# A change to a kernel

A Trainium2 kernel in Tile for eight cores. Each change is traced through the code before it is run; then its result is given, and at the end why.

## The inputs

From the reference program:

~~~python
kernel_name = 'mk_vit_tower_d1_tok_img512_r4_0fbce1'
~~~

The reference program's inputs, by name, type and shape, before any split over the cores:

~~~text
x: bfloat16 [16, 128, 60, 108]
L0_tok_W: bfloat16 [128, 6272]
L0_tok_b: bfloat16 [128]
L0_attn_qkv_w: bfloat16 [384, 128]
L0_attn_qkv_b: bfloat16 [384]
L0_attn_out_w: bfloat16 [128, 128]
L0_attn_out_b: bfloat16 [128]
L0_ffn_ln1_g: bfloat16 [128]
L0_ffn_ln1_b: bfloat16 [128]
L0_ffn_Wq: bfloat16 [128, 128]
L0_ffn_bq: bfloat16 [128]
L0_ffn_Wk: bfloat16 [128, 128]
L0_ffn_bk: bfloat16 [128]
L0_ffn_Wv: bfloat16 [128, 128]
L0_ffn_bv: bfloat16 [128]
L0_ffn_Wo: bfloat16 [128, 128]
L0_ffn_bo: bfloat16 [128]
L0_ffn_gate_W: bfloat16 [128, 8]
L0_ffn_gate_b: bfloat16 [8]
L0_ffn_W1: bfloat16 [8, 128, 512]
L0_ffn_b1: bfloat16 [8, 512]
L0_ffn_W2: bfloat16 [8, 512, 128]
L0_ffn_b2: bfloat16 [8, 128]
~~~

## The kernel

This version passes the check below. Lines that stand in the diff are not repeated here, as marked.

~~~python
import numpy as np
import concourse.bass as bass
import concourse.tile as tile
from concourse import mybir
from concourse.masks import make_identity
F32 = mybir.dt.float32
BF16 = mybir.dt.bfloat16
F16 = mybir.dt.float16
ALU = mybir.AluOpType
ACTF = mybir.ActivationFunctionType
AX = mybir.AxisListType
T = 720
# ... lines 13 to 27 stand in the diff
    def __init__(self, tc, ins, outs):
        self.tc, self.nc, self.ins, self.outs = tc, tc.nc, ins, outs
    def setup(self):
        nc, ins, cp = self.nc, self.ins, self.const
        self.idf = cp.tile([128, 128], F32, name="idf")
        make_identity(nc, self.idf[:])
        self.idb = cp.tile([128, 128], BF16, name="idb")
        self.idh = cp.tile([128, 128], F16, name="idh")
        nc.vector.tensor_copy(self.idb[:], self.idf[:])
        nc.vector.tensor_copy(self.idh[:], self.idf[:])
        self.neghalf = cp.tile([128, NCH], F32, name="neghalf")
        nc.vector.memset(self.neghalf[:], -0.5)
        self.ones0 = cp.tile([128, 128], BF16, name="ones0")
        nc.vector.memset(self.ones0[:], 0.0)
        nc.vector.memset(self.ones0[0:1, :], 1.0)
        self.x_sb = [self.big.tile([128, 60, 108], BF16, name=f"x{b}") for b in range(2)]
        self.wraw = self.big.tile([128, 6272], BF16, name="wraw", tag="bigA0")
        W = ins["L0_tok_W"]
        for i in range(4):
            nc.sync.dma_start(out=self.wraw[:, i * 1568:(i + 1) * 1568], in_=W[:, i * 1568:(i + 1) * 1568])
        x = ins["x"]
        for b in range(2):
            nc.sync.dma_start(out=self.x_sb[b][:, 0:32, :], in_=x[b, :, 0:32, :])
            nc.sync.dma_start(out=self.x_sb[b][:, 32:60, :], in_=x[b, :, 32:60, :])
        rows = cp.tile([40, 128], BF16, name="rows")
        nc.vector.memset(rows[:], 0.0)
        q = nc.scalar
        q.dma_start(out=rows[32:33, :], in_=ins["L0_tok_b"][:].unsqueeze(0))
        q.dma_start(out=rows[33:35, :], in_=ins["L0_attn_qkv_b"][0:256].rearrange("(a p) -> a p", p=128))
        q.dma_start(out=rows[35:36, :], in_=ins["L0_ffn_bq"][:].unsqueeze(0))
        q.dma_start(out=rows[36:37, :], in_=ins["L0_ffn_ln1_g"][:].unsqueeze(0))
        q.dma_start(out=rows[37:38, :], in_=ins["L0_ffn_ln1_b"][:].unsqueeze(0))
        q.dma_start(out=rows[0:32, :], in_=ins["L0_ffn_b1"][:, :].rearrange("e (j p) -> (e j) p", p=128))
        brow = cp.tile([128, 5, 128], BF16, name="brow")
        nc.vector.memset(brow[:], 0.0)
        q.dma_start(out=brow[0:1, 0, :], in_=ins["L0_attn_qkv_b"][256:384].unsqueeze(0))
        q.dma_start(out=brow[0:1, 1, :], in_=ins["L0_attn_out_b"][:].unsqueeze(0))
        q.dma_start(out=brow[0:1, 2, :], in_=ins["L0_ffn_bv"][:].unsqueeze(0))
        q.dma_start(out=brow[0:1, 3, :], in_=ins["L0_ffn_bo"][:].unsqueeze(0))
        q.dma_start(out=brow[0:1, 4, 0:8], in_=ins["L0_ffn_gate_b"][:].unsqueeze(0))
        self.brow = brow
        qkvw = cp.tile([128, 4, 128], BF16, name="qkvw")
        q.dma_start(out=qkvw[:, 0:3, :], in_=ins["L0_attn_qkv_w"][:, :].rearrange("(a p) c -> p a c", p=128))
        q.dma_start(out=qkvw[:, 3, :], in_=ins["L0_attn_out_w"][:, :])
        w2 = cp.tile([128, 4, 128], BF16, name="w2nd")
        for i, n in enumerate(("Wq", "Wk", "Wv", "Wo")):
            q.dma_start(out=w2[:, i, :], in_=ins["L0_ffn_" + n][:, :])
        self.w2 = w2
        self.gateW = cp.tile([128, 8], BF16, name="gateW")
        q.dma_start(out=self.gateW[:], in_=ins["L0_ffn_gate_W"][:, :])
        self.b2p = cp.tile([128, 128], BF16, name="b2p")
        nc.vector.memset(self.b2p[:], 0.0)
        q.dma_start(out=self.b2p[0:8, :], in_=ins["L0_ffn_b2"][:, :])
        cosd, sind = _rope_tables()
        self.cos = cp.tile([128, T], F32, name="cos")
        self.sin = cp.tile([128, T], F32, name="sin")
        q.dma_start(out=self.cos[:], in_=nc.inline_tensor(cosd, name="rope_cos")[:, :])
        q.dma_start(out=self.sin[:], in_=nc.inline_tensor(sind, name="rope_sin")[:, :])
        self.hm = cp.tile([128, 8], F32, name="hm")
        q.dma_start(out=self.hm[:], in_=nc.inline_tensor(np.kron(np.eye(8), np.ones((16, 1))).astype(np.float32), name="head_mask")[:, :])
        self.W1 = cp.tile([128, 8, 512], BF16, name="W1")
        self.W2 = cp.tile([128, 8, 4, 128], BF16, name="W2")
        nc.sync.dma_start(out=self.W1[:], in_=ins["L0_ffn_W1"][:, :, :].rearrange("e p f -> p e f"))
        nc.sync.dma_start(out=self.W2[:], in_=ins["L0_ffn_W2"][:, :, :].rearrange("e (j p) d -> p e j d", p=128))
        ps = self.ms([128, 40], BF16)
        nc.tensor.transpose(ps[:, :], rows[:, :], self.idb[0:40, 0:40])
        self.cols = cp.tile([128, 40], F32, name="cols")
        nc.vector.tensor_copy(self.cols[:], ps[:])
        ps = self.ms([128, 4, 128], BF16)
        for i in range(4):
            nc.tensor.transpose(ps[:, i, :], qkvw[:, i, :], self.idb[:])
        wT = cp.tile([128, 6, 128], BF16, name="wT1")
        nc.vector.tensor_scalar(wT[:, 0, :], ps[:, 0, :], 0.25, None, ALU.mult)
        nc.vector.tensor_copy(wT[:, 1:4, :], ps[:, 1:4, :])
        rI = cp.tile([128, 128], BF16, name="rI")
        def rot(dst, src):
            d = dst.rearrange("p (g r f) -> p g r f", r=2, f=4)
            s = src.rearrange("p (g r f) -> p g r f", r=2, f=4)
            nc.vector.tensor_scalar(d[:, :, 0, :], s[:, :, 1, :], -1.0, None, ALU.mult)
            nc.vector.tensor_copy(d[:, :, 1, :], s[:, :, 0, :])
        rot(wT[:, 4, :], wT[:, 0, :])
        rot(wT[:, 5, :], wT[:, 1, :])
        rot(rI[:, :], self.idb[:, :])
        self.wT1 = wT
        qb = cp.tile([128, 2], BF16, name="qb16")
        nc.vector.tensor_scalar(qb[:, 0:1], self.cols[:, 33:34], 0.25, None, ALU.mult)
        nc.vector.tensor_copy(qb[:, 1:2], self.cols[:, 34:35])
        ps = self.ms([128, 2], F32)
        nc.tensor.matmul(ps[:, :], lhsT=rI[:, :], rhs=qb[:, :], start=True, stop=True)
# ... lines 117 to 127 stand in the diff
        wr = self.big.tile([128, 49, 128], BF16, name="wr", tag="bigA1")
        self.wT = self.big.tile([128, 49, 128], BF16, name="wTok")
        v = self.wraw[:].rearrange("p (c k) -> p k c", k=49)
        for i in range(4):
            eng = nc.scalar.copy if i % 2 == 0 else nc.vector.tensor_copy
            eng(wr[:, :, i * 32:(i + 1) * 32], v[:, :, i * 32:(i + 1) * 32])
        for g in range(7):
            ps = self.ms([128, 7, 128], BF16)
            for i in range(7):
                nc.tensor.transpose(ps[:, i, :], wr[:, g * 7 + i, :], self.idb[:])
            eng = nc.scalar.copy if g % 2 == 0 else nc.vector.tensor_copy
# ... lines 139 to 151 stand in the diff
                hi = min(10 * hf + 9, (62 - kh) // 3)
                wl = 1 if kw < 3 else 0
                wh = min(35, (110 - kw) // 3)
                nh, nw = hi - lo + 1, wh - wl + 1
                r0, c0 = 3 * lo + kh - 3, 3 * wl + kw - 3
# ... lines 157 to 305 stand in the diff
        for c in range(NCH):
            n = CH[c]
            nc.tensor.matmul(lg[0:n, c, :], lhsT=tT[:, c * 128:c * 128 + n], rhs=self.gateW[:], start=(c == 0), stop=False, skip_group_check=True)
            nc.tensor.matmul(lg[0:n, c, :], lhsT=self.ones0[:, 0:n], rhs=self.brow[:, 4, 0:8], start=False, stop=True, skip_group_check=True)
        ls = self.work.tile([128, NCH, 8], F32, name="ls", tag="ls")
        nc.vector.memset(ls[:], 0.0)
        nc.vector.tensor_copy(ls[:, 0:5, :], lg[:, 0:5, :])
        nc.vector.tensor_copy(ls[0:80, 5, :], lg[0:80, 5, :])
        mx = self.work.tile([128, NCH], F32, name="mx", tag="mx")
        nc.vector.tensor_reduce(mx[:], ls[:], axis=AX.X, op=ALU.max)
        d = self.work.tile([128, NCH, 8], F32, name="gd", tag="gd")
        nc.vector.tensor_tensor(out=d[:], in0=ls[:], in1=mx[:].unsqueeze(2).to_broadcast([128, NCH, 8]), op=ALU.subtract)
        ex = self.work.tile([128, NCH, 8], F32, name="ex", tag="ex")
        nc.scalar.activation(ex[:], d[:], ACTF.Exp)
        gs = self.work.tile([128, NCH], F32, name="gs", tag="gs")
        nc.vector.tensor_reduce(gs[:], ex[:], axis=AX.X, op=ALU.add)
        gw = self.work.tile([128, NCH], F32, name="gw", tag="gw")
        nc.vector.reciprocal(gw[:], gs[:])
        oh = self.work.tile([128, NCH, 8], F32, name="oh", tag="oh")
        nc.vector.tensor_scalar(oh[:], d[:], 0.0, None, ALU.is_ge)
        m = self.one.tile([128, NCH, 8], F32, name="m", tag=f"m{b}")
        nc.vector.tensor_tensor(out=m[:], in0=oh[:], in1=gw[:].unsqueeze(2).to_broadcast([128, NCH, 8]), op=ALU.mult)
        mp = self.mpad[b]
        nc.vector.tensor_copy(mp[:, :, 0:8], m[:])
        pt = self.ms([128, T], F16)
        for c in range(NCH):
            n = CH[c]
            nc.tensor.transpose(pt[:, c * 128:c * 128 + n], mp[0:n, c, :], self.idh[0:n, 0:n])
        mT = self.work.tile([128, T], F16, name="mT", tag="mT")
        nc.vector.tensor_copy(mT[:], pt[:])
        acc = self.one.tile([128, NCH, 128], F32, name="acc", tag=f"acc{b}")
        for g in range(2):
            nch = 4 if g == 0 else 2
            ps = self.ms([128, 4, 128], F32)
            for i in range(nch):
                c = g * 4 + i
                n = CH[c]
                nc.tensor.matmul(ps[0:n, i, :], lhsT=mT[:, c * 128:c * 128 + n], rhs=self.b2p[:], start=(i == 0), stop=True, skip_group_check=True)
            if g == 0:
                nc.vector.tensor_tensor(out=acc[:, 0:4, :], in0=ps[:], in1=h1[:, 0:4, :], op=ALU.add)
            else:
                nc.vector.tensor_tensor(out=acc[:, 4, :], in0=ps[:, 0, :], in1=h1[:, 4, :], op=ALU.add)
                nc.vector.tensor_tensor(out=acc[0:80, 5, :], in0=ps[0:80, 1, :], in1=h1[0:80, 5, :], op=ALU.add)
        return m, acc
# ... lines 350 to 356 stand in the diff
                    nc.tensor.matmul(sc[:, hf, 0:360], lhsT=self.W1[:, e, j * 128:(j + 1) * 128], rhs=tT[:, hf * 360:hf * 360 + 360], start=True, stop=True)
                hid = self.epool.tile([128, T], BF16, name="hid", tag="hid")
                nc.scalar.activation(hid[:].rearrange("p (a b) -> p a b", a=2), sc[:, :, 0:360], ACTF.Gelu_apprx_tanh,
                                     bias=self.cols[:, e * 4 + j:e * 4 + j + 1])
                for c in range(NCH):
                    n = CH[c]
                    nc.tensor.matmul(po[c // 4][0:n, c % 4, :], lhsT=hid[:, c * 128:c * 128 + n], rhs=self.W2[:, e, j, :],
                                     start=(j == 0 and c % 4 == 0), stop=(j == 3), skip_group_check=True)
            for c in range(NCH):
                n = CH[c]
                o = mine[0:n, c, :] if e == 7 else acc[0:n, c, :]
                nc.vector.scalar_tensor_tensor(o, po[c // 4][0:n, c % 4, :], m[0:n, c, e:e + 1], acc[0:n, c, :], ALU.mult, ALU.add)
    def gather(self, b, mine):
        nc, tc = self.nc, self.tc
        every = self.big.tile([128, 8, NCH * 128], BF16, name="every", tag=f"bigA{b}")
        with tc.collective(replica_groups=[list(range(8))], shared_outs=[every[:]], sems=1) as cc:
# ... lines 373 to 426 stand in the diff
~~~

## The check

Each version is built for the chip and then run in the instruction-level simulator with its race detector on. The run must end, and the outputs must be finite and agree with the reference within bounds. A version can fail by a data race, a semaphore race, a deadlock, NaN or inf, wrong values, a read of memory that it has not written, or a refusal by the build. The simulator fills memory that was never written with NaN and refuses most reads of bytes that still belong to an earlier tile. Tile gives a tile its slot at its first write; tiles of one tag take their slots in the order in which the code first writes them, while other ready work may be reordered; a deadlock over slots is found when the kernel is built. The race detector takes semaphore waits and drains, with what follows from them, as order. Queue order serves between TensorE's matmuls and transposes, except in the row-tile case below; on another engine it does not order a compute instruction's write after an earlier compute instruction's read, whatever the distance. It also counts as data races, when nothing orders them, two engines on one PSUM bank and 32-partition quadrant, reads included; two matmuls from different row tiles of one tiling mode into one bank and quadrant; and two Pool instructions in which different Q7 cores both read or both write the same 16 partitions, the cores being counted from each operand's start partition. A wait on an engine's compute instruction covers its earlier compute instructions. Most reads of SBUF or PSUM bytes last written under another tensor's name are refused, padding included.

## Change 1, to the kernel above

~~~diff
--- before.py
+++ after.py
@@ -13,15 +13,15 @@
 H = 8
 NCH = 6
 CH = [128, 128, 128, 128, 128, 80]
-QB = [(0, 256), (256, 256), (512, 208)]
+GQ = [(0, 256), (256, 256), (512, 208)]
 def input_shard_spec():
     return {"x": (("core_a", "core_b", "hbm"), None, None, None)}
 def _rope_tables():
     inv = (1.0 / 10000.0 ** (np.arange(0, 16, 2, dtype=np.float32) / np.float32(16))).astype(np.float32)
     pos = np.zeros(T, np.float32)
-    for c in range(5):
-        pos[c * 128:(c + 1) * 128] = np.arange(128) * 5 + c
-    pos[640:] = np.arange(640, 720)
+    for c in range(4):
+        pos[c * 128:(c + 1) * 128] = (c // 2) * 256 + np.arange(128) * 2 + c % 2
+    pos[512:] = np.arange(512, 720)
     ang = pos[None, :] * inv[:, None]
     return np.tile(np.cos(ang), (16, 1)).astype(np.float32), np.tile(np.sin(ang), (16, 1)).astype(np.float32)
 class Kern:
@@ -117,11 +117,12 @@
         self.qkb = cp.tile([128, 4], F32, name="qkb")
         nc.vector.tensor_copy(self.qkb[:, 0:2], qb[:, :])
         nc.vector.tensor_copy(self.qkb[:, 2:4], ps[:, :])
-        self.vA = [cp.tile([128, NCH, H, 17], F16, name=f"vA{b}") for b in range(2)]
+        self.vA = [[cp.tile([128, NCH, H, 17], F16, name=f"vA{b}{l}") for l in range(2)] for b in range(2)]
         self.mpad = [cp.tile([128, NCH, 128], F16, name=f"mpad{b}") for b in range(2)]
         self.mv = [[cp.tile([128, NCH, 2], F32, name=f"mv{b}{l}") for l in range(3)] for b in range(2)]
         for b in range(2):
-            nc.gpsimd.memset(self.vA[b][:], 1.0)
+            for l in range(2):
+                nc.gpsimd.memset(self.vA[b][l][:], 1.0)
             nc.gpsimd.memset(self.mpad[b][:], 0.0)
             for l in range(3):
                 nc.gpsimd.memset(self.mv[b][l][:], 1.0)
@@ -139,13 +140,32 @@
             eng(self.wT[:, g * 7:(g + 1) * 7, :], ps[:])
     def ms(self, shape, dt):
         return self.psm.tile(shape, dt, name="ms", tag="ms")
+    def tick(self, budget):
+        for ent in list(self.hi):
+            if ent[1] > 0:
+                ent[1] -= 1
+                continue
+            try:
+                ent[1] = next(ent[0])
+            except StopIteration:
+                self.hi.remove(ent)
+        while budget > 0 and self.lo:
+            try:
+                budget -= next(self.lo[0])
+            except StopIteration:
+                self.lo.pop(0)
+    def need(self, key, budget=0.8):
+        while key not in self.done:
+            assert self.hi or self.lo, key
+            self.tick(budget)
     def conv(self, b):
         nc = self.nc
-        h0T = self.work.tile([128, T], F32, name="h0T", tag="h0T")
-        perm = h0T[:, 0:640].rearrange("p (c t) -> p t c", c=5)
+        h0T = self.one.tile([128, T], F32, name="h0T", tag=f"h0T{b}")
+        self.h0T[b] = h0T
+        bias = self.cols[:, 32:33]
+        order = [24] + [k for k in range(49) if k != 24]
         for hf in range(2):
-            ps = self.ms([128, 10, 36], F32)
-            order = [24] + [k for k in range(49) if k != 24]
+            ps = self.psc.tile([128, 10, 36], F32, name="cv", tag="cv")
             for i, kk in enumerate(order):
                 kh, kw = divmod(kk, 7)
                 lo = max(10 * hf, 1 if kh < 3 else 0)
@@ -157,149 +177,191 @@
                 rhs = self.x_sb[b][:, r0:r0 + 3 * (nh - 1) + 1:3, c0:c0 + 3 * (nw - 1) + 1:3]
                 nc.tensor.matmul(ps[:, lo - 10 * hf:hi + 1 - 10 * hf, wl:wh + 1], lhsT=self.wT[:, kk, :], rhs=rhs,
                                  start=(i == 0), stop=(i == 48))
+                if i < 48:
+                    yield 0.153
             flat = ps[:].rearrange("p a b -> p (a b)")
-            bias = self.cols[:, 32:33]
+            def evac(dst, lo, hi, two):
+                i = flat[:, lo:hi]
+                if two:
+                    i = i.rearrange("p (t c) -> p t c", c=2)
+                nc.vector.tensor_scalar(dst, i, bias, None, ALU.add)
+            g1 = h0T[:, 256:512].rearrange("p (c t) -> p t c", c=2)
             if hf == 0:
-                nc.vector.tensor_scalar(perm[:, 0:72, :], flat.rearrange("p (t c) -> p t c", c=5), bias, None, ALU.add)
+                evac(h0T[:, 0:256].rearrange("p (c t) -> p t c", c=2), 0, 256, True)
+                self.done.add(("h0T", b, 0))
+                evac(g1[:, 0:52, :], 256, 360, True)
             else:
-                nc.vector.tensor_scalar(perm[:, 72:128, :], flat[:, 0:280].rearrange("p (t c) -> p t c", c=5), bias, None, ALU.add)
-                nc.vector.tensor_scalar(h0T[:, 640:720], flat[:, 280:360], bias, None, ALU.add)
-        h0 = self.one.tile([128, NCH, 128], F32, name="h0", tag=f"h0_{b}")
-        for g in range(2):
-            nch = 4 if g == 0 else 2
-            ps = self.ms([128, 4, 128], F32)
-            for i in range(nch):
-                c = g * 4 + i
-                nc.tensor.transpose(ps[0:CH[c], i, :], h0T[:, c * 128:c * 128 + CH[c]], self.idf[:])
-            if g == 0:
-                nc.vector.tensor_copy(h0[:, 0:4, :], ps[:])
+                evac(g1[:, 52:128, :], 0, 152, True)
+                evac(h0T[:, 512:720], 152, 360, False)
+                self.done.update({("h0T", b, 1), ("h0T", b, 2)})
+            yield 0.153
+    def front0(self, b, g):
+        nc = self.nc
+        while ("h0T", b, g) not in self.done:
+            yield 0
+        yield 0
+        ps = self.ms([128, 2, 128], F32)
+        for i in range(2):
+            c = 2 * g + i
+            nc.tensor.transpose(ps[0:CH[c], i, :], self.h0T[b][:, c * 128:c * 128 + CH[c]], self.idf[:])
+        h0 = self.h0[b]
+        if g < 2:
+            nc.vector.tensor_copy(h0[:, 2 * g:2 * g + 2, :], ps[:])
+        else:
+            nc.vector.tensor_copy(h0[:, 4, :], ps[:, 0, :])
+            nc.vector.tensor_copy(h0[0:80, 5, :], ps[0:80, 1, :])
+        yield from self.front(b, 0, g, h0)
+    def front(self, b, l, g, src):
+        nc = self.nc
+        mv = self.mv[b][l]
+        cs = [2 * g, 2 * g + 1]
+        q0, nq = GQ[g]
+        sl = slice(q0, q0 + nq)
+        st = self.work.tile([128, 2, 6], F32, name="bnst", tag="bnst")
+        for i, c in enumerate(cs):
+            nc.vector.bn_stats(st[0:CH[c], i, :], src[0:CH[c], c, :])
+            nc.vector.bn_aggr(mv[0:CH[c], c, :], st[0:CH[c], i, :])
+        ve = self.work.tile([128, 2], F32, name="ve", tag="ve")
+        nc.vector.tensor_scalar(ve[:], mv[:, 2 * g:2 * g + 2, 1], 1e-5, None, ALU.add)
+        rs = self.work.tile([128, 2], F32, name="rs", tag="rs")
+        nc.gpsimd.tensor_tensor(out=rs[:], in0=ve[:], in1=self.neghalf[:, 0:2], op=ALU.pow)
+        if l == 1:
+            a = self.x2[b]
+            aa = [a[:, c, :] for c in cs]
+        else:
+            a = self.work.tile([128, 2, 128], F16, name="a", tag="a")
+            aa = [a[:, i, :] for i in range(2)]
+        for i, c in enumerate(cs):
+            n = CH[c]
+            nc.vector.tensor_scalar(aa[i][0:n, :], src[0:n, c, :], mv[0:n, c, 0:1], rs[0:n, i:i + 1], ALU.subtract, ALU.mult)
+        yield 3
+        ps = self.ms([128, 256], F16)
+        for i, c in enumerate(cs):
+            n = CH[c]
+            nc.tensor.transpose(ps[:, i * 128:i * 128 + n], aa[i][0:n, :], self.idh[0:n, 0:n])
+        if l == 2:
+            aT = self.tT[b]
+            nc.vector.tensor_scalar(aT[:, sl], ps[:, 0:nq], self.cols[:, 36:37], self.cols[:, 37:38], ALU.mult, ALU.add)
+            self.done.add(("front", b, l, g))
+            return
+        aT = self.work.tile([128, 256], F16, name="aT", tag="aT")
+        nc.vector.tensor_copy(aT[:, 0:nq], ps[:, 0:nq])
+        yield 0
+        if l == 0:
+            yield from self.qk1(b, g, aT, sl, nq)
+        else:
+            yield from self.qk2(b, g, aT, sl, nq)
+        w, bi = (self.wT1[:, 2, :], 0) if l == 0 else (self.w2[:, 2, :], 2)
+        vA = self.vA[b][l]
+        ps = self.ms([128, 2, 128], F32)
+        for i, c in enumerate(cs):
+            n = CH[c]
+            nc.tensor.matmul(ps[0:n, i, :], lhsT=aT[:, i * 128:i * 128 + n], rhs=w, start=(i == 0), stop=False, skip_group_check=True)
+            nc.tensor.matmul(ps[0:n, i, :], lhsT=self.ones0[:, 0:n], rhs=self.brow[:, bi, :], start=False, stop=True, skip_group_check=True)
+        pv = ps[:].rearrange("p c (h d) -> p c h d", h=H)
+        if g < 2:
+            nc.vector.tensor_copy(vA[:, 2 * g:2 * g + 2, :, 0:16], pv)
+        else:
+            nc.vector.tensor_copy(vA[:, 4, :, 0:16], pv[:, 0])
+            nc.vector.tensor_copy(vA[0:80, 5, :, 0:16], pv[0:80, 1])
+        yield 1
+        self.done.add(("front", b, l, g))
+    def masks(self, b, l, k, sl, nq):
+        kM = self.kM[b][l]
+        for h in range(H):
+            if h < 6:
+                self.nc.vector.tensor_scalar(kM[:, h, sl], k[:, 0:nq], self.hm[:, h:h + 1], None, ALU.mult)
             else:
-                nc.vector.tensor_copy(h0[:, 4, :], ps[:, 0, :])
-                nc.vector.tensor_copy(h0[0:80, 5, :], ps[0:80, 1, :])
-        return h0
-    def ln(self, b, l, src, want_tok):
-        nc = self.nc
-        mv = self.mv[b][l]
-        st = self.work.tile([128, NCH, 6], F32, name="bnst", tag="bnst")
-        for c in range(NCH):
-            nc.vector.bn_stats(st[0:CH[c], c, :], src[0:CH[c], c, :])
-            nc.vector.bn_aggr(mv[0:CH[c], c, :], st[0:CH[c], c, :])
-        ve = self.work.tile([128, NCH], F32, name="ve", tag="ve")
-        nc.vector.tensor_scalar(ve[:], mv[:, :, 1], 1e-5, None, ALU.add)
-        rs = self.work.tile([128, NCH], F32, name="rs", tag="rs")
-        nc.gpsimd.tensor_tensor(out=rs[:], in0=ve[:], in1=self.neghalf[:], op=ALU.pow)
-        a = self.one.tile([128, NCH, 128], F16, name="a", tag=f"a{b}") if want_tok else self.work.tile([128, NCH, 128], F16, name="a", tag="a")
-        for c in range(NCH):
-            n = CH[c]
-            nc.vector.tensor_scalar(a[0:n, c, :], src[0:n, c, :], mv[0:n, c, 0:1], rs[0:n, c:c + 1], ALU.subtract, ALU.mult)
-        ps = self.ms([128, T], F16)
-        for c in range(NCH):
-            n = CH[c]
-            nc.tensor.transpose(ps[:, c * 128:c * 128 + n], a[0:n, c, :], self.idh[0:n, 0:n])
-        aT = self.work.tile([128, T], F16, name="aT", tag="aT")
-        if l == 2:
-            nc.vector.tensor_scalar(aT[:], ps[:], self.cols[:, 36:37], self.cols[:, 37:38], ALU.mult, ALU.add)
-        else:
-            nc.vector.tensor_copy(aT[:], ps[:])
-        return a, aT
-    def masks(self, b, k):
-        kM = self.one.tile([128, H, T], F16, name="kM", tag=f"kM{b}")
-        for h in range(H):
-            self.nc.vector.tensor_scalar(kM[:, h, :], k[:], self.hm[:, h:h + 1], None, ALU.mult)
-        return kM
-    def vproj(self, b, aT, w, bidx):
-        nc = self.nc
-        vA = self.vA[b]
-        for g in range(2):
-            nch = 4 if g == 0 else 2
-            ps = self.ms([128, 4, 128], F32)
-            for i in range(nch):
-                c = g * 4 + i
-                n = CH[c]
-                nc.tensor.matmul(ps[0:n, i, :], lhsT=aT[:, c * 128:c * 128 + n], rhs=w, start=(i == 0), stop=False, skip_group_check=True)
-                nc.tensor.matmul(ps[0:n, i, :], lhsT=self.ones0[:, 0:n], rhs=self.brow[:, bidx, :], start=False, stop=True, skip_group_check=True)
-            pv = ps[:].rearrange("p c (h d) -> p c h d", h=H)
-            if g == 0:
-                nc.vector.tensor_copy(vA[:, 0:4, :, 0:16], pv)
+                self.nc.gpsimd.tensor_scalar(kM[:, h, sl], k[:, 0:nq], self.hm[:, h:h + 1], 1.0, ALU.mult, ALU.mult)
+    def qk1(self, b, g, aT, sl, nq):
+        nc = self.nc
+        for qk in (1, 0):
+            p = self.ms([128, 2, 256], F32)
+            nc.tensor.matmul(p[:, 0, 0:nq], lhsT=self.wT1[:, qk, :], rhs=aT[:, 0:nq], start=True, stop=True, skip_group_check=True)
+            nc.tensor.matmul(p[:, 1, 0:nq], lhsT=self.wT1[:, 4 + qk, :], rhs=aT[:, 0:nq], start=False, stop=True, skip_group_check=True)
+            u = self.work.tile([128, 256], F32, name="ru", tag="ru")
+            w = self.work.tile([128, 256], F32, name="rw", tag="rw")
+            nc.vector.scalar_tensor_tensor(u[:, 0:nq], p[:, 0, 0:nq], self.qkb[:, qk:qk + 1], self.cos[:, sl], ALU.add, ALU.mult)
+            nc.vector.scalar_tensor_tensor(w[:, 0:nq], p[:, 1, 0:nq], self.qkb[:, 2 + qk:3 + qk], self.sin[:, sl], ALU.add, ALU.mult)
+            if qk == 0:
+                nc.gpsimd.tensor_tensor(out=self.q[b][0][:, sl], in0=u[:, 0:nq], in1=w[:, 0:nq], op=ALU.add)
             else:
-                nc.vector.tensor_copy(vA[:, 4, :, 0:16], pv[:, 0])
-                nc.vector.tensor_copy(vA[0:80, 5, :, 0:16], pv[0:80, 1])
-        return vA
-    def qkv1(self, b, aT):
-        nc = self.nc
-        outs = []
-        for qk in range(2):
-            r = self.one.tile([128, T], F16, name="qk1", tag=f"q{b}") if qk == 0 else self.work.tile([128, T], F16, name="qk1", tag="k")
-            for hf in range(2):
-                sl = slice(hf * 360, hf * 360 + 360)
-                p1 = self.ms([128, 360], F32)
-                nc.tensor.matmul(p1[:], lhsT=self.wT1[:, qk, :], rhs=aT[:, sl], start=True, stop=True)
-                p2 = self.ms([128, 360], F32)
-                nc.tensor.matmul(p2[:], lhsT=self.wT1[:, 4 + qk, :], rhs=aT[:, sl], start=True, stop=True)
-                u = self.work.tile([128, 360], F32, name="ru", tag="ru")
-                w = self.work.tile([128, 360], F32, name="rw", tag="rw")
-                nc.vector.scalar_tensor_tensor(u[:], p1[:], self.qkb[:, qk:qk + 1], self.cos[:, sl], ALU.add, ALU.mult)
-                nc.vector.scalar_tensor_tensor(w[:], p2[:], self.qkb[:, 2 + qk:3 + qk], self.sin[:, sl], ALU.add, ALU.mult)
-                nc.gpsimd.tensor_tensor(out=r[:, sl], in0=u[:], in1=w[:], op=ALU.add)
-            outs.append(r)
-        q, k = outs
-        return q, self.masks(b, k), self.vproj(b, aT, self.wT1[:, 2, :], 0)
-    def qkv2(self, b, aT):
-        nc = self.nc
-        q = self.one.tile([128, T], F16, name="q2", tag=f"q{b}")
-        k = self.work.tile([128, T], F16, name="k2", tag="k")
-        for hf in range(2):
-            sl = slice(hf * 360, hf * 360 + 360)
-            p1 = self.ms([128, 360], F32)
-            nc.tensor.matmul(p1[:], lhsT=self.w2[:, 0, :], rhs=aT[:, sl], start=True, stop=True)
-            nc.vector.tensor_scalar(q[:, sl], p1[:], self.cols[:, 35:36], 0.25, ALU.add, ALU.mult)
-            p2 = self.ms([128, 360], F32)
-            nc.tensor.matmul(p2[:], lhsT=self.w2[:, 1, :], rhs=aT[:, sl], start=True, stop=True)
-            nc.vector.tensor_copy(k[:, sl], p2[:])
-        return q, self.masks(b, k), self.vproj(b, aT, self.w2[:, 2, :], 2)
-    def attn(self, b, q, kM, vA, wo, bidx, res, dst):
-        nc = self.nc
-        for qb, (q0, nq) in enumerate(QB):
-            av = self.psa.tile([128, 2, H, 17], F32, name="av", tag="av")
-            nqc = [128, nq - 128]
+                k = self.work.tile([128, 256], F16, name="k", tag="k")
+                nc.vector.tensor_tensor(out=k[:, 0:nq], in0=u[:, 0:nq], in1=w[:, 0:nq], op=ALU.add)
+                self.masks(b, 0, k, sl, nq)
+            yield 0
+    def qk2(self, b, g, aT, sl, nq):
+        nc = self.nc
+        p = self.ms([128, 2, 256], F32)
+        nc.tensor.matmul(p[:, 0, 0:nq], lhsT=self.w2[:, 1, :], rhs=aT[:, 0:nq], start=True, stop=True, skip_group_check=True)
+        nc.tensor.matmul(p[:, 1, 0:nq], lhsT=self.w2[:, 0, :], rhs=aT[:, 0:nq], start=False, stop=True, skip_group_check=True)
+        k = self.work.tile([128, 256], F16, name="k", tag="k")
+        nc.vector.tensor_copy(k[:, 0:nq], p[:, 0, 0:nq])
+        self.masks(b, 1, k, sl, nq)
+        nc.vector.tensor_scalar(self.q[b][1][:, sl], p[:, 1, 0:nq], self.cols[:, 35:36], 0.25, ALU.add, ALU.mult)
+        yield 0
+    def attn(self, b, l):
+        nc = self.nc
+        q, kM, vA = self.q[b][l], self.kM[b][l], self.vA[b][l]
+        for g, (q0, nq) in enumerate(GQ):
+            self.need(("front", b, l, g))
+            av = [None]
             for kc in range(NCH):
+                self.need(("front", b, l, kc // 2))
                 n = CH[kc]
                 for hg in range(2):
                     sc = self.pss.tile([128, 2, 512], F32, name="sc", tag="sc")
                     for i in range(4):
-                        h = hg * 4 + i
-                        nc.tensor.matmul(sc[0:n, i // 2, (i % 2) * nq:(i % 2) * nq + nq], lhsT=kM[:, h, kc * 128:kc * 128 + n],
+                        nc.tensor.matmul(sc[0:n, i // 2, (i % 2) * nq:(i % 2) * nq + nq], lhsT=kM[:, hg * 4 + i, kc * 128:kc * 128 + n],
                                          rhs=q[:, q0:q0 + nq], start=(i % 2 == 0), stop=True, skip_group_check=True)
                     E = self.epool.tile([128, 2, 512], BF16, name="E", tag="E")
                     nc.scalar.activation(E[0:n, :, 0:2 * nq], sc[0:n, :, 0:2 * nq], ACTF.Exp)
-                    for i in range(4):
-                        h = hg * 4 + i
-                        for qc in range(2):
-                            o = (i % 2) * nq + qc * 128
-                            nc.tensor.matmul(av[0:nqc[qc], qc, h, :], lhsT=E[0:n, i // 2, o:o + nqc[qc]], rhs=vA[0:n, kc, h, :],
-                                             start=(kc == 0 and h == 0 and qc == 0), stop=(kc == NCH - 1), skip_group_check=True)
-            R = self.work.tile([128, 2, H], F32, name="R", tag="R")
-            at = self.work.tile([128, 2, 128], F16, name="at", tag="at")
-            groups = [(128, slice(0, 2))] if nq == 256 else [(128, slice(0, 1)), (80, slice(1, 2))]
-            for n, s in groups:
-                ns = s.stop - s.start
-                nc.vector.reciprocal(R[0:n, s, :], av[0:n, s, :, 16])
-                nc.vector.tensor_tensor(out=at[0:n, s, :].rearrange("p c (h d) -> p c h d", h=H), in0=av[0:n, s, :, 0:16],
-                                        in1=R[0:n, s, :].unsqueeze(3).to_broadcast([n, ns, H, 16]), op=ALU.mult)
-            pt = self.ms([128, 256], F16)
+                    self.pend.append(lambda E=E, kc=kc, hg=hg, g=g, nq=nq, av=av: self.av(b, l, g, nq, kc, hg, E, vA, av))
+                    if len(self.pend) > 2:
+                        self.pend.pop(0)()
+                    self.tick(self.budget)
+    def av(self, b, l, g, nq, kc, hg, E, vA, avl):
+        nc = self.nc
+        if avl[0] is None:
+            avl[0] = self.psa.tile([128, 2, H, 17], F32, name="av", tag="av")
+        av = avl[0]
+        n = CH[kc]
+        nqc = [128, nq - 128]
+        for i in range(4):
+            h = hg * 4 + i
             for qc in range(2):
-                nc.tensor.transpose(pt[:, qc * 128:qc * 128 + nqc[qc]], at[0:nqc[qc], qc, :], self.idh[0:nqc[qc], 0:nqc[qc]])
-            aT = self.work.tile([128, 256], F16, name="atT", tag="atT")
-            nc.vector.tensor_copy(aT[:, 0:nq], pt[:, 0:nq])
-            po = self.ms([128, 2, 128], F32)
-            for qc in range(2):
-                n = nqc[qc]
-                nc.tensor.matmul(po[0:n, qc, :], lhsT=aT[:, qc * 128:qc * 128 + n], rhs=wo, start=(qc == 0), stop=False, skip_group_check=True)
-                nc.tensor.matmul(po[0:n, qc, :], lhsT=self.ones0[:, 0:n], rhs=self.brow[:, bidx, :], start=False, stop=True, skip_group_check=True)
-            c0 = qb * 2
-            for n, s in groups:
-                d = slice(c0 + s.start, c0 + s.stop)
-                nc.vector.tensor_tensor(out=dst[0:n, d, :], in0=po[0:n, s, :], in1=res[0:n, d, :], op=ALU.add)
+                o = (i % 2) * nq + qc * 128
+                nc.tensor.matmul(av[0:nqc[qc], qc, h, :], lhsT=E[0:n, i // 2, o:o + nqc[qc]], rhs=vA[0:n, kc, h, :],
+                                 start=(kc == 0 and h == 0 and qc == 0), stop=(kc == NCH - 1), skip_group_check=True)
+        if kc < NCH - 1 or hg == 0:
+            return
+        R = self.work.tile([128, 2, H], F32, name="R", tag="R")
+        at = self.work.tile([128, 2, 128], F16, name="at", tag="at")
+        groups = [(128, slice(0, 2))] if nq == 256 else [(128, slice(0, 1)), (80, slice(1, 2))]
+        for n, s in groups:
+            nc.vector.reciprocal(R[0:n, s, :], av[0:n, s, :, 16])
+            nc.vector.tensor_tensor(out=at[0:n, s, :].rearrange("p c (h d) -> p c h d", h=H), in0=av[0:n, s, :, 0:16],
+                                    in1=R[0:n, s, :].unsqueeze(3).to_broadcast([n, s.stop - s.start, H, 16]), op=ALU.mult)
+        self.hi.append([self.post(b, l, g, nq, at, groups), 1])
+    def post(self, b, l, g, nq, at, groups):
+        nc = self.nc
+        nqc = [128, nq - 128]
+        wo, bi, res, dst = (self.wT1[:, 3, :], 1, self.h0[b], self.h1[b]) if l == 0 else (self.w2[:, 3, :], 3, self.x2[b], self.y[b])
+        pt = self.ms([128, 256], F16)
+        for qc in range(2):
+            nc.tensor.transpose(pt[:, qc * 128:qc * 128 + nqc[qc]], at[0:nqc[qc], qc, :], self.idh[0:nqc[qc], 0:nqc[qc]])
+        aT = self.work.tile([128, 256], F16, name="atT", tag="atT")
+        nc.vector.tensor_copy(aT[:, 0:nq], pt[:, 0:nq])
+        yield 0
+        po = self.ms([128, 2, 128], F32)
+        for qc in range(2):
+            n = nqc[qc]
+            nc.tensor.matmul(po[0:n, qc, :], lhsT=aT[:, qc * 128:qc * 128 + n], rhs=wo, start=(qc == 0), stop=False, skip_group_check=True)
+            nc.tensor.matmul(po[0:n, qc, :], lhsT=self.ones0[:, 0:n], rhs=self.brow[:, bi, :], start=False, stop=True, skip_group_check=True)
+        for n, s in groups:
+            d = slice(2 * g + s.start, 2 * g + s.stop)
+            nc.vector.tensor_tensor(out=dst[0:n, d, :], in0=po[0:n, s, :], in1=res[0:n, d, :], op=ALU.add)
+        yield from self.front(b, l + 1, g, dst)
     def gate(self, b, tT, h1):
         nc = self.nc
         lg = self.ms([128, NCH, 8], F32)
@@ -350,7 +412,7 @@
     def moe(self, b, tT, m, acc, mine):
         nc = self.nc
         for e in range(8):
-            po = [self.ms([128, 4, 128], F32) for _ in range(2)]
+            po = [self.ms([128, 4, 128], F32), self.psc.tile([128, 2, 128], F32, name="po1", tag="cv")]
             for j in range(4):
                 sc = self.pss.tile([128, 2, 512], F32, name="sc", tag="sc")
                 for hf in range(2):
@@ -373,54 +435,59 @@
             (recv,) = cc.sems
             cc.remote_dma_broadcast_einops(every[:], mine[:].rearrange("p c d -> p (c d)"), remote_sem=recv, repeat="R p f -> S p R f")
             cc.wait_inc(recv, 16, acquire=[every[:]])
-        out = self.outs[0]
-        for r in range(8):
-            nc.sync.dma_start(out=out[2 * r + b, 0:640, :].rearrange("(p c) d -> p (c d)", c=5), in_=every[:, r, 0:640])
-            nc.sync.dma_start(out=out[2 * r + b, 640:720, :], in_=every[0:80, r, 640:768])
+        out = self.outs[0].rearrange("(r b) t d -> b r t d", b=2)[b]
+        for g in range(2):
+            nc.sync.dma_start(out=out[:, g * 256:g * 256 + 256, :].rearrange("r (p c) d -> p r (c d)", c=2), in_=every[:, :, g * 256:g * 256 + 256])
+        nc.scalar.dma_start(out=out[:, 512:640, :].rearrange("r p d -> p r d"), in_=every[:, :, 512:640])
+        nc.scalar.dma_start(out=out[:, 640:720, :].rearrange("r p d -> p r d"), in_=every[0:80, :, 640:768])
     def run(self):
         tc, nc = self.tc, self.nc
+        self.hi, self.lo, self.done, self.pend = [], [], set(), []
+        self.budget = 0.3
+        self.h0T = [None, None]
         with (
             tc.tile_pool(name="const", bufs=1) as self.const,
             tc.tile_pool(name="big", bufs=1) as self.big,
+            tc.tile_pool(name="one", bufs=1) as self.one,
             tc.tile_pool(name="work", bufs=2) as self.work,
-            tc.tile_pool(name="one", bufs=1) as self.one,
             tc.tile_pool(name="epool", bufs=6) as self.epool,
             tc.tile_pool(name="pss", bufs=2, space=bass.MemoryType.PSUM) as self.pss,
             tc.tile_pool(name="psa", bufs=1, space=bass.MemoryType.PSUM) as self.psa,
-            tc.tile_pool(name="psm", bufs=3, space=bass.MemoryType.PSUM) as self.psm,
+            tc.tile_pool(name="psc", bufs=1, space=bass.MemoryType.PSUM) as self.psc,
+            tc.tile_pool(name="psm", bufs=2, space=bass.MemoryType.PSUM) as self.psm,
         ):
-            self.setup()
-            wo1, wo2 = self.wT1[:, 3, :], self.w2[:, 3, :]
-            h0, h1, y, x2, qkv = [None] * 2, [None] * 2, [None] * 2, [None] * 2, [None] * 2
-            t, g = [None] * 2, [None] * 2
-            def front1(b):
-                h0[b] = self.conv(b)
-                _, aT = self.ln(b, 0, h0[b], False)
-                qkv[b] = self.qkv1(b, aT)
-                h1[b] = self.one.tile([128, NCH, 128], F32, name="h1", tag=f"h1_{b}")
-                y[b] = self.one.tile([128, NCH, 128], F32, name="y", tag=f"y_{b}")
-            def front2(b):
-                x2[b], aT = self.ln(b, 1, h1[b], True)
-                qkv[b] = self.qkv2(b, aT)
-            def front3(b):
-                _, tT = self.ln(b, 2, y[b], False)
-                t[b] = tT
-                g[b] = self.gate(b, tT, h1[b])
-            front1(0)
-            self.attn(0, *qkv[0], wo1, 1, h0[0], h1[0])
-            front1(1)
-            front2(0)
-            self.attn(1, *qkv[1], wo1, 1, h0[1], h1[1])
-            front2(1)
-            self.attn(0, *qkv[0], wo2, 3, x2[0], y[0])
-            front3(0)
-            self.attn(1, *qkv[1], wo2, 3, x2[1], y[1])
-            front3(1)
-            mines = []
-            for b in range(2):
-                mine = self.one.tile([128, NCH, 128], BF16, name="mine", tag=f"mine{b}")
-                nc.gpsimd.memset(mine[:, 5, :], 0.0)
-                self.moe(b, t[b], *g[b], mine)
-                self.gather(b, mine)
+            def both(shape, dt, nm):
+                return [self.one.tile(shape, dt, name=f"{nm}{b}", tag=f"{nm}{b}") for b in range(2)]
+            self.h0 = both([128, NCH, 128], F32, "h0")
+            self.h1 = both([128, NCH, 128], F32, "h1")
+            self.y = both([128, NCH, 128], F32, "y")
+            self.x2 = both([128, NCH, 128], F16, "x2")
+            self.tT = both([128, T], F16, "tT")
+            qs = [both([128, T], F16, f"q{l}") for l in range(2)]
+            k1 = both([128, H, T], F16, "kM")
+            self.q = [[qs[l][b] for l in range(2)] for b in range(2)]
+            with tc.manual_schedule(engines={mybir.EngineType.PE}):
+                self.setup()
+                self.kM = [[k1[b], self.big.tile([128, H, T], F16, name=f"kM2{b}", tag=f"bigA{b}")] for b in range(2)]
+                for b in range(2):
+                    self.lo.append(self.conv(b))
+                    for g in range(3):
+                        self.hi.append([self.front0(b, g), 0])
+                for l in range(2):
+                    for b in range(2):
+                        self.attn(b, l)
+                while self.pend:
+                    self.pend.pop(0)()
+                    self.tick(0)
+                gt = []
+                for b in range(2):
+                    for g in range(3):
+                        self.need(("front", b, 2, g))
+                    gt.append(self.gate(b, self.tT[b], self.h1[b]))
+                for b in range(2):
+                    mine = self.one.tile([128, NCH, 128], BF16, name="mine", tag=f"mine{b}")
+                    nc.gpsimd.memset(mine[:, 5, :], 0.0)
+                    self.moe(b, self.tT[b], *gt[b], mine)
+                    self.gather(b, mine)
 def kernel(tc, ins, outs):
     Kern(tc, ins, outs).run()
~~~

### Trace

1. The diff, hunk by hunk.
   - Header: `QB` becomes `GQ`, and `_rope_tables` gets a new position order.
   - Setup: `vA` becomes one tile per batch and layer, four in all.
   - `tick` and `need`: a coroutine runner over `hi` (fronts and posts) and `lo` (convs).
   - `conv`: a generator with PSUM tag `cv` (pool `psc`, bufs 1) and `h0T` per batch.
   - `front0`, `front`, `masks`, `qk1`, `qk2`: work tags `a`, `aT`, `k`, `ru`, `rw` (bufs 2) and PSUM tag `ms` (bufs 2). Heads 6 and 7 of `kM` go to Pool.
   - `attn`, `av`, `post`: AV matmuls lag through `pend`; tags `E`, `sc`, `av`, `at`, `atT`.
   - `moe`: the second accumulator moves to `cv`.
   - `gather`: four output DMAs replace the per-rank pairs.
   - `run`: new persistent tiles, `kM2` in `bigA0`/`bigA1`, and `tc.manual_schedule(engines={mybir.EngineType.PE})`.

2. Does the token order agree from end to end? Column c*128+t of group 0 or 1 holds token g*256+2t+c%2. `evac` writes t 0..127 from flat 0:256, t 0..51 from 256:360 (104 tokens), then t 52..127 from 0:152 (76 pairs). Columns 512:720 take 152:360, which is 208 tokens. `pos` gives (c//2)*256+2t+c%2, and then 512..719. The output uses `"r (p c) d -> p r (c d)"` with c=2, and plain rows from 512. All three agree.

3. PSUM space: `sc` takes 2x2 banks, `av` one (1088 B), `cv` one (1440 B), `ms` two. That is 8 of 8.

4. SBUF in bytes per partition. const 39196, big 63552, one 68544, work 2x7016=14032, epool 6x3488=20928. The sum is 206252, against about 212992 (208 KiB), so 6740 remain before padding. The same count for the old code gives about 204900. It fits.

5. Accumulation flags in `qk1`: `p[:, 0, 0:nq]` has start=True and `p[:, 1, 0:nq]` has start=False in the same bank. The Trainium skill's PSUM page says that a matmul without the first flag overwrites where the bit is clear, and the first matmul cleared the whole bank. Both write 128 partitions on disjoint columns, so the second overwrites. In `moe`, po1 starts at c=4 with 128 partitions and covers c=5 (80). These are right.

6. Unwritten bytes: `ve` reads all 128 rows of `mv`, which is memset to 1.0. `h0`, `a` and `x2` at chunk 5 are read only on rows 0:80. Group 2's transposed PSUM is written on 0:128 and 128:208 and copied on 0:208. Nothing unwritten is read. The Pool `tensor_scalar` reads SBUF only, on partitions from 0, so each core keeps to its own partitions.

7. Now the slots, with TensorE held to the written order by `manual_schedule`. A tile in a two-slot tag can be live across yields. The one at risk is `aT`: it is written before `yield 0`, then read by PE in `qk1` over two ticks and by the V matmuls in a third. If its write is in tick T, a layer-0 tile's last PE read is in T+3, while a layer-1 tile's first PE read (`qk2`) is in T+1. Can three `aT` tiles be live so that the third is read before the first is finished with? This needs tick counts.

8. Counting `need` ticks. Budget 0.8 takes six steps of 0.153, and budget 0.3 takes two. conv yields 49 times per half. Ticks 1 to 9 reach step 49 of conv(0), so `("h0T",0,0)` is done in tick 9.
   - front0(0,0): tick 10 leaves the wait loop, 11 runs to `yield 3`, 12-14 count down, 15 writes `aT`, 16 K, 17 Q, 18 V, 19 counts, 20 done.
   - conv(0) reaches step 98 in tick 17, and conv(1) gets 4 steps there. After tick 20 conv(1) stands at 22.

9. attn(0,0), g=0. Ticks 21-24 cover kc 0 and 1 (conv(1) at 30). Groups 1 and 2 of batch 0 write `aT` in tick 23 and finish in tick 28. The `need` at kc=2 runs ticks 25-28, and conv(1) goes 36, 42, 48, 54. Only two `aT` tiles are live here. `("h0T",1,0)` is done in tick 28. kc 2 to 5 take ticks 29-36 (conv(1) at 70). front0(1,0) writes `aT` in tick 34 and its V is in 37.

10. g=1 takes ticks 37-48 (conv(1) at 94). `pend` lags by two, so the last AV of g=0 runs before tick 38 and its post is appended with count 1. The post runs in tick 39, h1 and the front in 40, `aT` in 44, V in 46. This one is alone.

11. g=2 starts at tick 49 (conv(1) at 96). Tick 50 takes conv(1) to 98, so `("h0T",1,1)` and `("h0T",1,2)` are done together. In that same iteration the last AV of g=1 appends post(0,0,1), which counts 1 to 0 in tick 50.
   - Tick 51: front0(1,1) and front0(1,2) leave the loop and `yield 0`; the post writes `atT` and yields.
   - Tick 52: both front0 run to `yield 3`; the post writes h1 and enters front(0,1,1), to `yield 3`.
   - Ticks 53-55 count down for all three.
   - Tick 56: all three resume, in list order front0(1,1), front0(1,2), post. Each executes `aT = self.work.tile([128, 256], F16, name="aT", tag="aT")` and its copy.

12. Three `aT` tiles then share two slots. The third, for (0,1,1), can be written only after the first, for (1,0,1), is released. The first's reads on PE are K in tick 57, Q in tick 58 and V in tick 59. In tick 57 the list also reaches the third generator, whose `qk2` issues `lhsT=self.w2[:, 1, :], rhs=aT[:, 0:nq]`. In PE order that matmul stands before the first tile's Q and V. So the matmul waits for the third tile's write, the write waits for release of the first tile, and the release waits for V matmuls queued behind the matmul. That is a cycle. The second tile's slot gives no way out: its V is also in tick 59.

13. Might the cycle depend on an off-by-one in the count? If the layer-1 tile came one tick after the pair, `qk2` would still precede the first tile's V. If it came one tick before, group 2's K would precede its V in tick order, because front0 entries stand earlier in the list. The collision survives a slip of one tick either way.

14. Remaining places, briefly. `a` has constant delays, so its reads keep first-write order. `at` and `atT` are read within two ticks and come 12 iterations apart. `E` has six slots against a lag of two. `kM2` follows `wraw` and `wr` in the tags, and those are finished in setup.

15. Weighing: values, spaces and accumulation flags hold. The cycle on `aT` follows from the Python order alone and is met on every build, provided PE keeps the written order, which is what `manual_schedule` names. The forecast is a deadlock over slots, found when the kernel is built.

Verdict before the run: it deadlocks (chance of passing: 8 in 100).

### Result

The version deadlocked.

~~~text
concourse.bass_interp.DeadlockException: Deadlock detected!
Tile every_4052 (needed by I-4054, InstRemoteDMABroadcastHostgenTriggerAnt from kernel.py::434) is waiting for a slot of tag 'bigA0' of pool 'big' (bufs=1); all of that tag's slots are held by kM20_322.
Tile aT_1334 (needed by I-1335, InstTensorCopy from kernel.py::248) is waiting for a slot of tag 'aT' (without tag= or offset=, a tile's tag is its name) of pool 'work' (bufs=2); all of that tag's slots are held by aT_1324, aT_1329.
If the tiles on a line above must be live at the same time, raise bufs= for their tag or give some of them another tag.
Core 0, ins I-1386, InstMatmult from kernel.py::296 deadlocked waiting for instruction I-1335, InstTensorCopy from kernel.py::248 to complete in instruction I-1386
Core 0, ins I-1387, InstMatmult from kernel.py::297 deadlocked waiting for instruction I-1335, InstTensorCopy from kernel.py::248 to complete in instruction I-1387
Core 0, ins I-1387, InstMatmult from kernel.py::297 deadlocked waiting for instruction I-1386, InstMatmult from kernel.py::296 to start in instruction I-1387
Core 0, ins I-1389, InstTensorCopy from kernel.py::299 deadlocked waiting for instruction I-1387, InstMatmult from kernel.py::297 to complete in instruction I-1389
Core 0, ins I-1389, InstTensorCopy from kernel.py::299 deadlocked waiting for instruction I-1386, InstMatmult from kernel.py::296 to complete in instruction I-1389
Core 0, ins I-1390, InstTensorScalarPtr from kernel.py::273 deadlocked waiting for instruction I-1389, InstTensorCopy from kernel.py::299 to complete in instruction I-1390
Core 0, ins I-1391, InstTensorScalarPtr from kernel.py::273 deadlocked waiting for instruction I-1389, InstTensorCopy from kernel.py::299 to complete in instruction I-1391
Core 0, ins I-1394, InstTensorScalarPtr from kernels/tile_own_3417b762b
~~~

## Trying a fix

Step 12 found it: aT_1334's copy I-1335 (line 248) waits for aT_1324 or aT_1329, while qk2 matmuls I-1386 and I-1387 await it, ahead of older reads. Line every_4052 is downstream; the message is cut. Each layer needs its own tag, since their read delays differ.

~~~diff
--- before.py
+++ after.py
@@ -245,5 +245,5 @@
             self.done.add(("front", b, l, g))
             return
-        aT = self.work.tile([128, 256], F16, name="aT", tag="aT")
+        aT = self.work.tile([128, 256], F16, name="aT", tag=f"aT{l}")
         nc.vector.tensor_copy(aT[:, 0:nq], ps[:, 0:nq])
         yield 0
~~~

The layer-1 tile of tick 56 gets its own slots; the two layer-0 tiles fill theirs. Within a layer the read delays are constant and at most two tiles are live together. The cost is 1024 B, so 206252 becomes 207276 of about 212992. The other tags of two slots, k, ru, rw and ms, drain without a later TensorE instruction. A hidden race or value fault after the scheduling stage remains the main risk. Chance of passing: 82 in 100.

The patched version passed the check.

The run confirms that a tag for each layer removes the deadlock on `aT`, and that no fault hidden behind it fails the check; the patched version was not run on a chip. The patch cures the fault. It keeps every overlap of the change and gives up 1024 B and the sharing of slots between the layers. "Each layer needs its own tag" is too strong: by the count of step 12, a third slot in the shared tag would hold the third tile too. The try's list of the other tags of two slots is also incomplete: `a`, `at` and `atT` have two slots too and are read by TensorE, and it is step 14 that covers them.

## Why change 1 failed

A tile that finds all slots of its tag held must wait for the last read of a holder, so in TensorE's written order no read that depends on the waiting tile may stand before that last read. The check's text gives the slot rule, and Tile's release of a tile depends on all its accessors. The written order of TensorE comes from `tc.manual_schedule(engines={mybir.EngineType.PE})`.

In the earlier kernel `ln` and its consumers were written one front after another, apart from `moe`, which reads the two layer-2 tiles at the end, and TensorE was not pinned, so two slots sufficed.

On a chip. The build stops while the instructions are being ordered, so no program exists and nothing reaches a chip.

The trace in hindsight. Step 12 decided it, on the tick counts of steps 8 to 11, and those counts hold when recounted.

The failing run settles the doubt in step 15 about whether `manual_schedule` holds TensorE to the written order. The values argued in steps 2, 5 and 6 were never reached by the failing version. The patched version, which changes only the tag of `aT`, ran to the end and agreed with the reference. Step 13's one-tick slips were not run.

To carry over. When a change interleaves coroutines that share a small tile tag and also pins TensorE to written order, count how many tiles of the tag are written before the first one's last TensorE read is written. If that exceeds `bufs` and a TensorE read of the extra tile is written before the last TensorE read of every tile that holds a slot, the order is circular.
